# A change to a kernel

A Trainium2 kernel in raw Bass for eight cores. Each change is traced through the code before it is run; then its result is given, and at the end why.

## The inputs

From the reference program:

~~~python
kernel_name = 'mk_recurrent_d1_jaxref_1024_19e06c'
def setup_inputs(seed: int = 0):
    np.random.seed(seed)
    _w = jnp.asarray
    def _L0_attn_setup():
        import jax, jax.numpy as jnp
        import numpy as np
        EMBED_DIM = 1024
        NUM_HEADS = 16
        CONTEXT = 250
        MAX_PERIOD = 10000.0
        HEAD_DIM = EMBED_DIM // NUM_HEADS
        def _apply_rope(q, k):
            B, H, T, D = q.shape
            ds = jnp.arange(D // 2, dtype=jnp.float32)
            freqs = jnp.exp(ds * (-np.log(MAX_PERIOD) * 2.0 / D))
            ts = jnp.arange(T, dtype=jnp.float32)
            ang = ts[:, None] * freqs[None, :]
            cos = jnp.cos(ang)
            sin = jnp.sin(ang)
            def rot(x):
                xr = x.reshape(B, H, T, D // 2, 2)
                xa, xb = (xr[..., 0], xr[..., 1])
                ya = xa * cos - xb * sin
                yb = xa * sin + xb * cos
                return jnp.stack([ya, yb], axis=-1).reshape(B, H, T, D)
            return (rot(q), rot(k))
        key = jax.random.key(seed)
        k1, k2, k3 = jax.random.split(key, 3)
        B, T = (2, 2048)
        query = jax.random.normal(k1, (B, T, EMBED_DIM), jnp.float32)
        in_proj_w = jax.random.normal(k2, (3 * EMBED_DIM, EMBED_DIM), jnp.float32) * EMBED_DIM ** (-0.5)
        out_proj_w = jax.random.normal(k3, (EMBED_DIM, EMBED_DIM), jnp.float32) * EMBED_DIM ** (-0.5)
        return {'query': query, 'in_proj_w': in_proj_w, 'out_proj_w': out_proj_w}
    _L0_attn_in = _L0_attn_setup()
    def _L0_ffn_setup():
        import jax, jax.numpy as jnp
        import numpy as np
        import math
        D_IN = 1024
        FEATURES = (4096, 4096, 1024)
        BATCH, SEQ = (8, 2048)
        def _conn_dense(kernel_bool, x):
            w = jnp.where(kernel_bool, jnp.float32(1.0), jnp.float32(-1.0))
            return x @ w
        key = jax.random.key(seed)
        kx, kk0, kk1, kk2 = jax.random.split(key, 4)
        x = jax.random.normal(kx, (BATCH, SEQ, D_IN), dtype=jnp.float32)
        k0 = jax.random.randint(kk0, (2 * D_IN, FEATURES[0]), 0, 2).astype(jnp.bool_)
        k1 = jax.random.randint(kk1, (FEATURES[0], FEATURES[1]), 0, 2).astype(jnp.bool_)
        k2 = jax.random.randint(kk2, (FEATURES[1], FEATURES[2]), 0, 2).astype(jnp.bool_)
        s0 = jnp.asarray(1.0 / math.sqrt(2 * D_IN), dtype=jnp.float32)
        s1 = jnp.asarray(1.0 / math.sqrt(FEATURES[0]), dtype=jnp.float32)
        s2 = jnp.asarray(1.0 / math.sqrt(FEATURES[1]), dtype=jnp.float32)
        return {'x': x, 'k0': k0, 'k1': k1, 'k2': k2, 's0': s0, 's1': s1, 's2': s2}
    _L0_ffn_in = _L0_ffn_setup()
    _d = {
        "L0_attn_query": _L0_attn_in["query"],
        "L0_attn_in_proj_w": _L0_attn_in["in_proj_w"],
        "L0_attn_out_proj_w": _L0_attn_in["out_proj_w"],
        "L0_ffn_k0": _L0_ffn_in["k0"],
        "L0_ffn_k1": _L0_ffn_in["k1"],
        "L0_ffn_k2": _L0_ffn_in["k2"],
        "L0_ffn_s0": _L0_ffn_in["s0"],
        "L0_ffn_s1": _L0_ffn_in["s1"],
        "L0_ffn_s2": _L0_ffn_in["s2"],
    }
    _x0 = _d["L0_attn_query"]
    _d["L0_attn_query"] = jax.random.normal(jax.random.fold_in(jax.random.key(seed), 1), (8, 2048, 1024), dtype=_x0.dtype)
    del _x0
    return _d
~~~

## The kernel

This version passes the check below. Parts that the changes do not touch are left out, as marked.

~~~python
import numpy as np
import ml_dtypes
import concourse.bass as bass
import concourse.mybir as mybir
from concourse.bass_utils import run_bass_kernel_spmd
F32 = mybir.dt.float32
F16 = mybir.dt.float16
BF16 = mybir.dt.bfloat16
F8 = mybir.dt.float8e4
U8 = mybir.dt.uint8
U16 = mybir.dt.uint16
U32 = mybir.dt.uint32
AF = mybir.ActivationFunctionType
ALU = mybir.AluOpType
T_SEQ = 2048
DM = 1024
NB = 4
NR = 7
NSG = 8
WARM = 96
WARM_LN = 10
NEG_BIG = -1.0e30
H2_SCALE = 2.0 ** -9
# ... lines 24 to 29 stand in the diff
M1, M6, M2, M7, M5, M4, M3 = range(7)
HF = 16 * 256
F2_PRODUCTS = [("M1", (0, 2), True), ("M2", (0, 2), False), ("M6", (1, 4), True), ("M7", (1, 4), False),
               ("M4", (1, 4), False), ("M5", (3, 5), True), ("M3", (3, 5), False)]
F1_, F2_, F6_, F7_, F4_, F5_, F3_ = range(7)
OUT_PLAIN = [(0, 0), (1, 0), (2, 0), (3, 0), (0, 1), (1, 1), (2, 1), (3, 1)]
OUT_ORDER = [(0, 0), (1, 0), (2, 0), (3, 0), (2, 1), (3, 1), (0, 1), (1, 1)]
OP_BANK = [6, 7, 0, 2, 1, 4, 6, 7]
# ... lines 38 to 52 left out
def build_nc():
# ... lines 54 to 56 left out
    dk0a = nc.dram_tensor("k0a", [8, 128, 4096], U8, kind="ExternalInput")
# ... lines 58 to 65 left out
    dout = nc.dram_tensor("out", [T_SEQ, DM], F32, kind="ExternalOutput")
# ... lines 67 to 77 left out
    ring = [sbuf(f"ring{i}", [128, 4096], U8) for i in range(NR)]
# ... lines 79 to 100 left out
    gb = [sbuf(f"g{i}", [128, 512], F32) for i in range(2)]
    ob = [sbuf(f"ob{i}", [128, 512], F32) for i in range(4)]
    q1, u2, u3, c22, c21, c12 = gb + ob
# ... lines 104 to 108 left out
    s1, s2, s3, s4 = (at_h1(name, form, 0, [128, 4096], F16)
                      for name, form in (("s1", H11), ("s2", H21), ("s3", H22), ("s4", T4)))
    y1 = at_h1("y1", T2, 0, [128, 1024], F32)
    y2 = at_h1("y2", T2, 1, [128, 1024], F32)
# ... lines 113 to 119 left out
    fin = sbuf("fin", [128, 1], F32)
# ... lines 121 to 124 left out
    ps = [nc.alloc_psum_tensor(f"ps{i}", [128, 512], F32) for i in range(8)]
    def sem(name):
        return nc.alloc_semaphore(name)
    s_x = [sem(f"dma_x{i}") for i in range(5)]
# ... lines 129 to 132 left out
    s_R = [sem(f"dma_ring{i}") for i in range(NR)]
    s_RC = [sem(f"dma_ring_cast{i}") for i in range(NR)]
    s_st = [sem(f"dma_ring_store{i}") for i in range(NR)]
# ... lines 136 to 138 left out
    s_k0b = [sem(f"dma_k0b{i}") for i in range(4)]
    s_ob = [sem(f"dma_ob{i}") for i in range(4)]
    s_out = [sem(f"dma_out{i}") for i in range(4)]
# ... lines 142 to 150 left out
    p_op = sem("pe_outproj")
# ... lines 152 to 174 left out
    v_w1 = sem("dve_w1_forms")
# ... lines 176 to 182 left out
    p_f2 = sem("pe_f2_product")
    a_y1 = sem("act_f2_first")
    a_silu = sem("act_silu")
    v_S = sem("dve_h2_forms")
    v_y2 = sem("dve_f2_y2")
    v_y3 = sem("dve_f2_y3")
    v_f21 = sem("dve_f2_c21")
    v_f22 = sem("dve_f2_c22")
    v_f12 = sem("dve_f2_c12")
# ... lines 192 to 199 left out
    v_mul = sem("dve_prod")
    v_out = sem("dve_out")
# ... lines 202 to 208 left out
    def pf2(b, q, i):
        return 14 * (b - 1) + 2 * q + i + 1
    def w2_done(b, q, i):
        return 8 + 6 * (b - 1) + 2 * (F1_, F2_, F3_).index(q) + i + 1
    def out_order(b):
        return OUT_ORDER if b else OUT_PLAIN
    def pw(b, s, j):
        return 7 * (NSG * b + s) + j + 1
    def f0_tile(t):
        return t // 4 * 2 + t % 4 // 2 + t % 2 * 16
# ... lines 219 to 225 stand in the diff
            if g in (3, 7):
                entries += [(b, "v", g // 4 * 2), (b, "v", g // 4 * 2 + 1)]
        for s in range(NSG):
            if b == 0:
                entries += [(0, "A11", s), (0, "A21", s), (0, "A22", s), (0, "A12", s)]
            else:
                entries += [(b, "w1", 7 * s + j) for j in range(7)]
        if b == 0:
            for half in range(2):
                entries += [(b, "w2", 4 * half + kg) for kg in range(3)]
                entries += [(b, "wo", 2 * half), (b, "wo", 2 * half + 1), (b, "w2", 4 * half + 3)]
        else:
            entries += [(b, "g2", 2 * q + i) for q in (F1_, F2_, F6_) for i in range(2)]
            entries += [(b, "wo", 0), (b, "wo", 1)]
            entries += [(b, "g2", 2 * q + i) for q in (F7_, F4_, F5_) for i in range(2)]
            entries += [(b, "wo", 2), (b, "wo", 3)]
            entries += [(b, "g2", 2 * F3_ + i) for i in range(2)]
    at = {key: n for n, key in enumerate(entries)}
    def wp_index(kind, i):
        return {"qk": i if i < 4 else i + 2, "v": 4 + i if i < 2 else 8 + i, "wo": 12 + i}[kind]
    def cast(n):
        return entries[n][1] in ("qk", "v", "wo")
    def landed(n):
        before = [cast(m) for m in range(n % NR, n + 1, NR)]
        return (s_RC if cast(n) else s_R)[n % NR], 16 * before.count(cast(n))
    stored = ("k0a", "A11", "A21", "A22", "A12")
    n_stores = [0] * NR
    readers = []
    for n, (b, kind, i) in enumerate(entries):
        r = {
            "qk": lambda: [(p_qk, 16 * b + 2 * i + 2)],
            "v": lambda: [(p_v, 8 * b + 4 * (i // 2) + 4)],
            "wo": lambda: [(p_op, 8 * b + 4 * (i // 2) + 4)],
            "k0a": lambda: [(p_main, m0(0, 4 * i + 3) + 1)],
# ... lines 260 to 263 left out
            "A12": lambda: [(p_w1, pw(0, i, M2))],
            "w1": lambda: [(p_w1, pw(b, i // 7, i % 7))],
            "w2": lambda: [(p_kg, 3 * (i // 4) + i % 4 + 1)] if i % 4 < 3 else [(p_main, m2(i) + 1)],
            "g2": lambda: [(p_f2, pf2(b, i // 2, 1))],
        }[kind]()
        if b == 0 and kind in stored:
# ... lines 270 to 282 stand in the diff
                else:
                    yield kind, g
            if g in (3, 7):
                for tt in range(4):
                    yield "v", 4 * (g // 4) + tt
    def ln_tile(b, k, part):
        t, r = divmod(k - part, 4)
        return [4 * (b + 1) + t] if b + 1 < NB and r == 0 and t >= 0 else []
# ... lines 291 to 313 left out
    with nc.Block() as block:
        @block.sync
        def _(e):
            def load(n):
                b, kind, i = entries[n]
                if cast(n):
                    return
                if n >= NR:
                    for sem_, value in readers[n - NR]:
                        e.wait_ge(sem_, value)
                if kind == "g2" and b == 1 and i == 2 * F6_:
                    e.wait_ge(s_stT1, 32)
                    e.wait_ge(s_stT, 96)
                src = {
                    "g2": lambda: {F1_: dk2.ap()[i % 2], F2_: dk2.ap()[2 + i % 2], F3_: dk2.ap()[6 + i % 2],
                                   F5_: dw2.ap()[0, i % 2], F6_: dw2.ap()[1, i % 2], F7_: dw2.ap()[2, i % 2],
                                   F4_: dw2.ap()[3, i % 2]}[i // 2],
                    "k0a": lambda: dk0a.ap()[i], "w0": lambda: dw0.ap()[i],
                    "A11": lambda: dk1.ap()[i, 0], "A21": lambda: dk1.ap()[i, 1],
                    "A22": lambda: dk1.ap()[i, 2], "A12": lambda: dk1.ap()[i, 3],
                    "w1": lambda: dw1.ap()[i // 7, i % 7], "w2": lambda: dk2.ap()[i],
                }[kind]()
                e.dma_start(ring[n % NR][:], src).then_inc(s_R[n % NR], 16)
            def store(n):
                b, kind, i = entries[n]
                src = ring[n % NR][:]
                if kind == "k0a":
                    e.wait_ge(v_w0, 3 * i + 3)
                    e.dma_start(dw0.ap()[i], src).then_inc(s_st[n % NR], 16)
                elif kind == "A11":
                    e.wait_ge(v_w1, w1(i, W_A11))
                    e.dma_start(dw1.ap()[i, M1], src).then_inc(s_st[n % NR], 16)
                elif kind == "A22":
                    e.wait_ge(v_w1, w1(i, W_A22))
                    e.dma_start(dw1.ap()[i, M4], src).then_inc(s_st[n % NR], 16)
                elif kind == "A12":
                    e.wait_ge(v_w1, w1(i, W_A12))
                    e.dma_start(dw1.ap()[i, M2], src).then_inc(s_st[n % NR], 16)
                elif kind == "A21":
                    e.wait_ge(v_w1, w1(i, W_S3))
                    e.dma_start(dw1.ap()[i, M7], src).then_inc(s_st[n % NR], 16)
            def store_S1_S2(s):
                e.wait_ge(v_w1, w1(s, W_S1))
# ... lines 357 to 362 left out
            def store_rest(s):
                for kind in ("A21", "A22", "A12"):
                    store(at[0, kind, s])
                store_S4(s)
            def store_out(b, n0, n1):
                for n in range(n0, n1):
                    tt, half = out_order(b)[n]
                    e.wait_ge(v_out, 8 * b + n + 1)
                    rows = slice(b * 512 + tt * 128, b * 512 + (tt + 1) * 128)
                    e.dma_start(dout.ap()[rows, half * 512:half * 512 + 512], ob[tt][:]).then_inc(s_out[tt], 16)
# ... lines 373 to 390 left out
            def load_x(b, j):
                if j or b:
                    e.wait_ge(v_xn, 4 * (b + 1) + j)
                row = (b + 1) * 512 + j * 128
                e.dma_start(xb[:], dx.ap()[row:row + 128, :]).then_inc(s_x[4], 16)
            for t in range(4):
                e.dma_start(xb0[t][:], dx.ap()[t * 128:(t + 1) * 128, :]).then_inc(s_x[t], 16)
# ... lines 398 to 401 left out
            def load_k0b(g):
                if g >= 4:
                    e.wait_ge(v_w0, 3 * (g - 4) + 2)
                e.dma_start(k0b[g % 4][:], dk0b.ap()[g]).then_inc(s_k0b[g % 4], 16)
            for n, (b, kind, i) in enumerate(entries):
# ... lines 407 to 412 left out
                if kind == "A12" and i:
                    store(at[0, "A11", i - 1])
                    store_S1_S2(i - 1)
                if b == 0 and n >= LAG and kind in ("qk", "k0a", "v"):
                    store(n - LAG)
                if b == 0 and kind == "w2":
                    if i == 0:
                        store(at[0, "A11", NSG - 1])
                        store_S1_S2(NSG - 1)
                        store_rest(NSG - 1)
                if b == 1 and kind == "w0" and i == 0:
                    for k in range(NR):
# ... lines 425 to 429 left out
                if kind == "w1" and i % 14 == 7 and b + 1 < NB:
# ... lines 431 to 434 left out
                if kind == "k0a":
                    load_k0b(i)
                if kind == "k0a" and i == 0:
                    load_tables(0)
                if kind == "k0a" and i == 5:
# ... lines 440 to 442 left out
                if kind == "w0":
                    if i == 0:
                        load_tables(b)
                    if i == 1 and b > 1:
                        store_out(b - 1, 4, 6)
                    if i == 3:
                        store_out(b - 1, 6 if b > 1 else 4, 8)
                if kind == "w2" and i == 7:
                    store_out(0, 0, 4)
                if kind == "g2" and i == 2 * F5_ + 1:
# ... lines 453 to 461 stand in the diff
                b, kind, i = entries[n]
# ... lines 463 to 472 stand in the diff
                        load_cast(n)
                for half in range(2):
                    load_cast(at[b, "wo", 2 * half])
                    load_cast(at[b, "wo", 2 * half + 1])
                    for tt, _ in out_order(b)[4 * half:4 * half + 4]:
                        if half == 0 and b == 0:
                            e.wait_ge(p_kg, 2)
                        elif half == 0:
                            e.wait_ge(a_rl, 3 * NSG * (b + 1))
                            e.wait_ge(p_f2, pf2(b, F2_, 1))
                        else:
                            e.wait_ge(s_out[tt], 16 * (2 * b + half))
                        rows = slice(b * 512 + tt * 128, b * 512 + (tt + 1) * 128)
                        e.dma_start(ob[tt][:], dx.ap()[rows, half * 512:half * 512 + 512]).then_inc(s_ob[tt], 16)
        @block.tensor
        def _(e):
            bank_free = {}
            def wait_bank(bk):
                if bk in bank_free:
                    e.wait_ge(*bank_free[bk])
            def ln_transposes(t, bk):
                e.wait_ge(v_xn, t + 1)
                wait_bank(bk)
                for c in range(8):
                    ins = e.transpose(ps[bk][:].bitcast(F16)[:, c * 128:(c + 1) * 128],
                                      xr[t % 2][:, c * 128:(c + 1) * 128], ident[:])
                ins.then_inc(p_xT, 1)
                bank_free[bk] = (a_xT, t + 1)
            def scores(b, p):
                c, i = divmod(p, 4)
                n = 32 * b + p
                for hh in range(2):
                    bk = 2 + 2 * (n % 2) + hh
                    wait_bank(bk)
                    o = hh * 64
                    for buf, kcol, scol, w in key_parts(b, i):
                        ins = e.matmul(ps[bk][:, scol:scol + w],
# ... lines 510 to 512 left out
                    ins.then_inc(p_sc, 1)
                    bank_free[bk] = (v_ttr, 2 * n + hh + 1)
            def prob_transposes(b, p):
# ... lines 516 to 520 left out
                for hh in range(2):
                    for o in range(f, 384, 128):
                        ins = e.transpose(ps[6][:].bitcast(F16)[:, hh * 384 + o:hh * 384 + o + 128],
                                          Pb[n % 2][:, hh * 384 + o:hh * 384 + o + 128], ident[:])
                ins.then_inc(p_pt, 1)
                bank_free[6] = (a_pt, n + 1)
            def attend(b, p):
# ... lines 528 to 535 left out
                for o in range(f, 384, 128):
                    kt = 4 * b + i - 2 + o // 128
                    for hh in range(2):
                        h = 2 * c + hh
                        ins = e.matmul(ps[7][hh * 64:hh * 64 + 64, i * 128:(i + 1) * 128],
# ... lines 541 to 543 left out
                ins.then_inc(p_av, 1)
                if i == 3:
                    bank_free[7] = (a_av, 8 * b + c + 1)
            def outproj(b, n):
                tt, half = out_order(b)[n]
                bk = OP_BANK[n] if b else 4 + tt
                if n % 4 == 0:
                    e.wait_ge(a_av, 8 * b + 8)
                    e.wait_ge(*landed(at[b, "wo", 2 * half]))
                    e.wait_ge(*landed(at[b, "wo", 2 * half + 1]))
                wait_bank(bk)
                for c in range(8):
                    w = ring[at[b, "wo", 2 * half + c // 4] % NR][:].bitcast(BF16)
                    ins = e.matmul(ps[bk][:], aT[:, c * 512 + tt * 128:c * 512 + tt * 128 + 128],
                                   w[:, c % 4 * 512:c % 4 * 512 + 512], start=c == 0, stop=c == 7)
                ins.then_inc(p_op, 1)
                bank_free[bk] = (v_mul, 8 * b + n + 1)
            def third_layer_0(b):
                for half in range(2):
                    for kg in range(4):
                        j = 4 * half + kg
                        e.wait_ge(v_w2, j + 1)
                        if half == 0 and kg < 2:
                            done = 4 * kg + 4
                            e.wait_ge(a_c11, done)
                            e.wait_ge(a_rl, 3 * done)
                        w = ring[at[0, "w2", j] % NR][:].bitcast(F8)
                        for tt in range(4):
                            if kg == 0:
                                wait_bank(tt)
                            for kc in range(8):
                                k = 8 * kg + kc
                                ins = e.matmul(ps[tt][:], h2[:, k * 512 + tt * 128:k * 512 + tt * 128 + 128],
                                               w[:, kc * 512:kc * 512 + 512], start=k == 0, stop=k == 31)
                            if kg == 3:
                                ins.then_inc(p_main, 1)
                                bank_free[tt] = (a_main, m2(4 * half + tt) + 1)
                            elif tt == 3:
                                ins.then_inc(p_kg, 1)
                        if half == 0 and kg == 1:
                            for p in range(28, 32):
                                attend(0, p)
# ... lines 586 to 594 stand in the diff
                            e.wait_ge(v_w2, w2_done(b, q, 1))
                        elif i == 0:
                            e.wait_ge(*landed(at[b, "g2", 2 * q]))
                            e.wait_ge(*landed(at[b, "g2", 2 * q + 1]))
                        if opens:
                            wait_bank(bk)
                        if q == F1_:
                            e.wait_ge(a_c11, NSG * (b + 1))
                        elif q == F2_:
                            e.wait_ge(a_y1, n2 + 1)
                            e.wait_ge(a_rl, 3 * NSG * (b + 1) - 1)
                            bank_free[bk] = (a_silu, 8 * (b - 1) + i + 1)
                        elif q == F6_:
                            e.wait_ge(v_S, 4 * (b - 1) + 2)
                        elif q == F7_:
                            e.wait_ge(v_S, 4 * (b - 1) + 3)
                            e.wait_ge(v_y2, n2 + 1)
                        elif q == F4_:
                            e.wait_ge(v_y3, n2 + 1)
                            bank_free[bk] = (v_f21, n2 + 1)
                        elif q == F3_:
                            e.wait_ge(v_S, 4 * (b - 1) + 4)
                            e.wait_ge(v_f22, n2 + 1)
                            bank_free[bk] = (v_f12, n2 + 1)
                        for kc in range(16):
                            w = ring[at[b, "g2", 2 * q + kc // 8] % NR][:].bitcast(F8)
                            col = kc * 256 + i * 128
                            if q == F1_:
                                lhs = h2[:, kc * 512 + i * 128:kc * 512 + i * 128 + 128]
                            elif q == F2_:
                                lhs = h2[:, (16 + kc) * 512 + i * 128:(16 + kc) * 512 + i * 128 + 128]
                            elif q == F4_:
                                lhs = h2[:, (16 + kc) * 512 + 256 + i * 128:(16 + kc) * 512 + 256 + i * 128 + 128]
                            else:
                                lhs = {F6_: s2, F7_: s3, F5_: s1, F3_: s4}[q][:, col:col + 128]
                            ins = e.matmul(ps[bk][:], lhs, w[:, kc % 8 * 512:kc % 8 * 512 + 512],
                                           start=opens and kc == 0, stop=kc == 15, skip_group_check=not opens)
                        ins.then_inc(p_f2, 1)
# ... lines 633 to 642 left out
            for i in range(WARM):
                e.transpose(ps[7][:].bitcast(F16)[:, 0:128], ident[:], ident[:])
            for t in range(4):
                ln_transposes(t, t)
                for i in range(WARM_LN):
                    e.transpose(ps[7][:].bitcast(F16)[:, 0:128], ident[:], ident[:])
            for b in range(NB):
# ... lines 650 to 654 left out
                for kind, j in phase_a(b):
                    if kind == "f":
                        bk = j % 3
                        wait_bank(bk)
                        n = at[b, "w0" if b else "k0a", j // 4]
# ... lines 660 to 664 left out
                        w = ring[n % NR][:].bitcast(F8)
                        for kc in range(8):
                            col = (j % 4 * 8 + kc) * 128
                            ins = e.matmul(ps[bk][:], w[:, col:col + 128], xn[:, kc * 512:kc * 512 + 512],
                                           start=kc == 0, stop=kc == 7)
                        ins.then_inc(p_main, 1)
                        bank_free[bk] = (a_main, m0(b, j) + 1)
                    elif kind == "v":
                        half, tt = divmod(j, 4)
                        bk = 6 + tt % 2
                        wait_bank(bk)
                        if tt == 0:
                            e.wait_ge(*landed(at[b, "v", 2 * half]))
                            e.wait_ge(*landed(at[b, "v", 2 * half + 1]))
                        for kc in range(8):
                            w = ring[at[b, "v", 2 * half + kc // 4] % NR][:].bitcast(BF16)
                            ins = e.matmul(ps[bk][:], xn[:, kc * 512 + tt * 128:kc * 512 + tt * 128 + 128],
                                           w[:, kc % 4 * 512:kc % 4 * 512 + 512], start=kc == 0, stop=kc == 7)
                        ins.then_inc(p_v, 1)
                        bank_free[bk] = (a_v, 8 * b + j + 1)
                    else:
                        isk = kind == "k"
                        bk = 4 + isk
                        wait_bank(bk)
# ... lines 689 to 692 left out
                        for kc in range(8):
                            col = (isk * 8 + kc) * 128
                            ins = e.matmul(ps[bk][:], w[:, col:col + 128],
                                           xn[:, kc * 512:kc * 512 + 512], start=kc == 0, stop=kc == 7)
                        ins.then_inc(p_qk, 1)
                        bank_free[bk] = (v_rope, 16 * b + 2 * j + isk + 1)
                e.wait_ge(v_rope, 16 * b + 16)
                for s in range(NSG):
                    n1 = NSG * b + s
                    for q in range(224):
                        j, ab, kc = q // 32, q % 32 // 16, q % 16
                        name, which, opens, form = PRODUCTS[j]
                        bk = f1_bank(s, which)
# ... lines 706 to 716 left out
                        if ab == 0 and kc == 0:
# ... lines 718 to 721 left out
                            elif j == M1:
                                e.wait_ge(v_w1, w1(s, W_A11))
# ... lines 724 to 727 left out
                            elif j == M2:
                                e.wait_ge(v_w1, w1(s, W_A12))
                                w = ring[at[0, "A12", s] % NR][:].bitcast(F8)
                            elif j == M7:
                                e.wait_ge(v_w1, w1(s, W_S3))
                                w = ring[at[0, "A21", s] % NR][:].bitcast(F8)
                            elif j == M5:
                                e.wait_ge(v_w1, w1(s, W_S1))
                                w = wS1[s % 2][:].bitcast(F8)
                            elif j == M4:
                                e.wait_ge(v_w1, w1(s, W_A22))
# ... lines 739 to 764 left out
                        ins = e.matmul(ps[bk][:, ab * 256:ab * 256 + 256],
# ... lines 766 to 769 left out
                        if ab == 1 and kc == 15:
                            ins.then_inc(p_w1, 1)
# ... lines 772 to 775 left out
        def _(e):
            def ln_inv(t):
# ... lines 778 to 781 left out
                e.activation(lnst[:, o + 15:o + 16], lnst[:, o + 14:o + 15], AF.Exp, scale=-0.5).then_inc(a_inv, 1)
# ... lines 783 to 801 left out
            def f1_q1(b, s):
# ... lines 803 to 806 left out
                elif b:
                    e.wait_ge(v_out, 8 * b)
                e.copy(q1[:], ps[f1_bank(s, 0)][:]).then_inc(a_q1, 1)
            def f1_c11(b, s):
                e.wait_ge(p_w1, pw(b, s, M2))
                e.activation(h2_half(s, 0, 0), pair(ps[f1_bank(s, 0)]), AF.Relu, scale=sg[:, 1:2]).then_inc(a_c11, 1)
            def f1_relu(b, s, which, ready, kh, nh):
                e.wait_ge(ready, NSG * b + s + 1)
                e.activation(h2_half(s, kh, nh), pair(which), AF.Relu, scale=sg[:, 1:2]).then_inc(a_rl, 1)
            def exps(b, p):
# ... lines 817 to 820 left out
                for hh in range(2):
                    e.wait_ge(v_ttr, 2 * n + hh + 1)
                    cs = slice(hh * 384 + f, hh * 384 + 384)
                    col = 2 * (n % 2) + hh
                    e.activation(Pb[n % 2][:, cs], Tb[n % 2][:, cs], AF.Exp, bias=mng[:, col:col + 1], scale=-1.0,
                                 accum_out=sums[:, col:col + 1]).then_inc(a_exp, 1)
            def normalise(b, p):
# ... lines 828 to 831 left out
                e.activation(pr, pr, AF.Copy, scale=rec[:, 2 * (n % 2):2 * (n % 2) + 1]).then_inc(a_p, 1)
            def form_S2(s, half):
                cols = slice(2048 * half, 2048 * half + 2048)
                e.wait_ge(v_w1, w1(s, W_Y))
# ... lines 836 to 840 left out
            def form_S4(s, half):
                z = wS4[s % 2][:, 2048 * half:2048 * half + 2048]
                e.wait_ge(v_w1, w1(s, W_Z))
                e.activation(z.bitcast(F8), z, AF.Copy, bias=-4.0, scale=2.0, saturate=False).then_inc(a_S4, 1)
# ... lines 845 to 861 left out
            def av_evict(b, c):
                e.wait_ge(p_av, 32 * b + 4 * c + 4)
                e.copy(aT[:, c * 512:(c + 1) * 512], ps[7][:]).then_inc(a_av, 1)
# ... lines 865 to 871 left out
            for b in range(NB):
                for kind, j in phase_a(b):
                    if kind == "f":
# ... lines 875 to 880 left out
                        e.activation(dst, pair(ps[j % 3]), AF.Relu, scale=sg[:, 0:1]).then_inc(a_main, 1)
                    elif kind == "v":
                        half, tt = divmod(j, 4)
# ... lines 884 to 887 left out
                        e.copy(vv[b % 2][:, tt * 1024 + half * 512:tt * 1024 + half * 512 + 512],
                               ps[6 + tt % 2][:]).then_inc(a_v, 1)
# ... lines 890 to 935 left out
                f1_relu(b, NSG - 1, c12, v_c12, 0, 1)
                if b:
                    for i in range(2):
                        cols = slice(512 * i, 512 * i + 512)
                        e.wait_ge(p_f2, pf2(b, F1_, i))
# ... lines 941 to 947 stand in the diff
                            e.wait_ge(v_w3, 7 * i + 3)
                            e.activation(wU[i][:].bitcast(F8), wQ[i][:], AF.Copy, bias=-3.0, scale=2.0,
                                         saturate=False).then_inc(a_T2, 1)
                        for i in range(2):
                            e.wait_ge(v_w3, 2 * i + 16)
                            e.activation(wQ[i][:].bitcast(F8), wQ[i][:], AF.Copy, bias=-4.0, scale=2.0,
# ... lines 954 to 958 left out
                    if b == 0:
                        src = ps[n % 4][:]
                        e.wait_ge(p_main, m2(n) + 1)
                    elif n < 2:
                        src = ps[F2_PRODUCTS[F2_][1][n]][:]
                        e.wait_ge(p_f2, pf2(b, F2_, n))
# ... lines 965 to 967 left out
                    elif n < 6:
                        src = y3[:, cols]
                        e.wait_ge(v_f22, n2 + 1)
                    else:
                        src = y2[:, cols]
                        e.wait_ge(v_f12, n2 + 1)
# ... lines 974 to 979 stand in the diff
            def ln_stat(t, buf, dma, count):
                o = 16 * (t % 2)
                e.wait_ge(dma, count)
                if t >= 2:
                    e.wait_ge(a_inv, t - 1)
# ... lines 985 to 1000 left out
            def conv0(g):
                n = at[0, "k0a", g]
                ka, kb = ring[n % NR], k0b[g % 4]
                e.wait_ge(s_k0b[g % 4], 16 * (g // 4 + 1))
                e.tensor_scalar(kb[:].bitcast(U32), kb[:].bitcast(U32), 0x01010101, None,
                                op0=ALU.bitwise_xor).then_inc(v_w0, 1)
                e.wait_ge(*landed(n))
                e.wait_ge(v_w0, 3 * g + 1)
                e.tensor_add(ka[:].bitcast(U16), ka[:].bitcast(U16), kb[:].bitcast(U16)).then_inc(v_w0, 1)
                e.wait_ge(v_w0, 3 * g + 2)
                e.tensor_scalar(ka[:].bitcast(U32), ka[:].bitcast(U32), 6, 0xC0C0C0C0, op0=ALU.logical_shift_left,
                                op1=ALU.bitwise_xor).then_inc(v_w0, 1)
            def w1_step(s, step):
                a, c, d, b = (ring[at[0, k, s] % NR][:] for k in ("A11", "A21", "A22", "A12"))
# ... lines 1015 to 1022 left out
                if step == W_X1:
                    e.wait_ge(*landed(at[0, "A21", s]))
                    e.wait_ge(*landed(at[0, "A22", s]))
                    if s >= 2:
                        e.wait_ge(p_w1, pw(0, s - 2, M5))
                        e.wait_ge(s_stS1[s % 2], 16 * (s // 2))
                    ins = add(x1, c, d)
                elif step == W_NA:
                    e.wait_ge(*landed(at[0, "A11", s]))
                    if s >= 2:
                        e.wait_ge(p_w1, pw(0, s - 2, M3))
# ... lines 1034 to 1040 stand in the diff
                    ins = bits(x1, 6, 0xC0C0C0C0)
                elif step == W_NC:
                    e.wait_ge(v_w1, w1(s, W_X1))
                    ins = bits(c, 0, 0x01010101)
                elif step == W_X3:
                    e.wait_ge(v_w1, w1(s, W_NC))
                    ins = add(c, a, c)
                elif step == W_S3:
                    e.wait_ge(v_w1, w1(s, W_X3))
                    ins = bits(c, 6, 0xC0C0C0C0)
                elif step == W_A11:
                    e.wait_ge(v_w1, w1(s, W_X3))
                    ins = bits(a, 7, 0xB8B8B8B8)
                elif step == W_A22:
                    ins = bits(d, 7, 0xB8B8B8B8)
                elif step == W_NY:
                    e.wait_ge(a_S2, 2 * s + 2)
                    ins = bits(y, 0, 0x03030303)
                elif step == W_Z:
                    e.wait_ge(*landed(at[0, "A12", s]))
                    e.wait_ge(v_w1, w1(s, W_NY))
                    ins = add(y, y, b)
                else:
                    e.wait_ge(v_w1, w1(s, W_Z))
                    ins = bits(b, 7, 0xB8B8B8B8)
                ins.then_inc(v_w1, 1)
            def weight_steps(s, *steps):
                for step in steps:
                    w1_step(s, step)
            def row_max(b, p):
# ... lines 1071 to 1074 left out
                for hh in range(2):
                    col = 2 * (n % 2) + hh
                    e.wait_ge(p_sc, 2 * n + hh + 1)
                    e.tensor_tensor_reduce(Tb[n % 2][:, hh * 384 + f:hh * 384 + 384],
                                           ps[2 + 2 * (n % 2) + hh][:, f:384], mask[:, f:384], scale=-0.125,
                                           scalar=3.0e38, op0=ALU.add, op1=ALU.min,
                                           accum_out=mng[:, col:col + 1]).then_inc(v_ttr, 1)
# ... lines 1082 to 1093 left out
            def conv2(kind, b, j):
                n = at[b, kind, j]
                w = ring[n % NR][:].bitcast(U32)
# ... lines 1097 to 1132 left out
            def h2_forms(b, *forms):
# ... lines 1134 to 1137 left out
                for form in forms:
# ... lines 1139 to 1142 left out
                    elif form == 2:
                        e.wait_ge(v_S, 4 * (b - 1) + 1)
                        e.tensor_sub(f(s2), f(s1), a(0, 0)).then_inc(v_S, 1)
                    elif form == 3:
                        e.tensor_sub(f(s3), a(0, 0), a(0, 1)).then_inc(v_S, 1)
# ... lines 1148 to 1159 stand in the diff
                if b:
                    e.wait_ge(a_silu, 8 * (b - 1) + n + 1)
                else:
                    e.wait_ge(a_main, m2(n) + 1)
                e.wait_ge(p_op, gn + 1)
                s = ps[OP_BANK[n] if b else 4 + tt]
                e.tensor_mul(gb[n % 2][:], gb[n % 2][:], s[:]).then_inc(v_mul, 1)
                e.wait_ge(s_ob[tt], 16 * (2 * b + half + 1))
                e.wait_ge(v_mul, gn + 1)
                e.tensor_add(ob[tt][:], gb[n % 2][:], ob[tt][:]).then_inc(v_out, 1)
# ... lines 1170 to 1182 left out
            def f1_u2(b, s):
# ... lines 1184 to 1186 left out
                e.tensor_add(u2[:], ps[f1_bank(s, 1)][:], q1[:]).then_inc(v_u2, 1)
            def f1_u3(b, s):
                e.wait_ge(p_w1, pw(b, s, M7))
                e.tensor_add(u3[:], ps[f1_bank(s, 1)][:], q1[:]).then_inc(v_u3, 1)
            def f1_c22(b, s):
# ... lines 1192 to 1196 left out
                e.tensor_add(c22[:], ps[f1_bank(s, 0)][:], u3[:]).then_inc(v_c22, 1)
            def f1_c21(b, s):
# ... lines 1199 to 1202 left out
                e.tensor_add(c21[:], ps[f1_bank(s, 1)][:], q1[:]).then_inc(v_c21, 1)
            def f1_c12(b, s):
# ... lines 1205 to 1208 left out
                e.tensor_add(c12[:], ps[f1_bank(s, 0)][:], u2[:]).then_inc(v_c12, 1)
            def rope(b, g, isk, own):
                n = 16 * b + 2 * g + isk
                dst = kT[b % 2] if isk else qT
                bank = ps[4 + isk]
# ... lines 1214 to 1217 left out
                e.stream_shuffle(sw[:], bank[:], swmask).then_inc(v_own, 1)
                e.tensor_mul(tr[:], bank[:], cosb[:]).then_inc(v_own, 1)
# ... lines 1220 to 1222 left out
                e.tensor_add(dst[:, g * 512:(g + 1) * 512], tr[:], sw[:]).then_inc(v_rope, 1)
                return own + 3
            e.memset(eps[:], 1e-5).then_inc(v_own, 1)
            own += 1
            own = ln_stat(0, xb0[0], s_x[0], 16)
            for t in range(1, 4):
# ... lines 1229 to 1234 stand in the diff
            e.wait_ge(v_own, own)
            e.tensor_scalar_add(sg[:], sg[:], -1.0).then_inc(v_own, 1)
            own += 1
            e.wait_ge(v_own, own)
            e.tensor_mul(sab[:], sg[:], sc[:]).then_inc(v_own, 1)
            own += 1
            e.wait_ge(v_own, own)
            e.tensor_scalar(fin[:], sc[:, 2:3], sab[:, 1:2], sab[:, 0:1], op0=ALU.mult, op1=ALU.mult).then_inc(v_own, 1)
            own += 1
            e.wait_ge(v_own, own)
            e.tensor_scalar_mul(fin[:], fin[:], 8.0 / H2_SCALE).then_inc(v_own, 1)
            own += 1
# ... lines 1247 to 1253 stand in the diff
                    for k in (0, 1):
                        e.wait_ge(s_stS1[k], 16 * 4)
# ... lines 1256 to 1267 stand in the diff
                    w1_step(0, W_A22)
                    e.wait_ge(s_mask, 16)
                else:
                    for tt in range(4):
                        e.wait_ge(s_out[tt], 16 * 2 * b)
                for k in range(16):
# ... lines 1274 to 1279 left out
                        f1_u3(b, s)
                    for p in (2 * k, 2 * k + 1):
                        normalise(b, p)
                    for t in ln_tile(b, k, 2):
                        ln_norm(t, xb)
                    if b == 0 and s == 0 and k == 0:
# ... lines 1286 to 1301 stand in the diff
                    for t in ln_tile(b, k, 1):
                        own = ln_stat(t, xb, s_x[4], 16 * (t - 3))
                if b == 0:
                    conv2("w2", 0, 0)
                    conv2("w2", 0, 1)
# ... lines 1307 to 1309 left out
                    for n in range(8):
                        if n == 4:
                            w2_sums()
                        output(0, n)
                else:
                    conv2("g2", b, 2 * F1_)
                    conv2("g2", b, 2 * F1_ + 1)
                    f1_c12(b, NSG - 1)
                    conv2("g2", b, 2 * F2_)
                    conv2("g2", b, 2 * F2_ + 1)
                    h2_forms(b, 1, 2, 3)
                    f2_sum(b, y2, F6_, y1, a_y1, v_y2)
                    h2_forms(b, 4)
                    output(b, 0)
                    output(b, 1)
                    f2_sum(b, y3, F7_, y1, a_y1, v_y3)
                    f2_sum(b, y1, F4_, y1, a_y1, v_f21)
                    output(b, 2)
                    output(b, 3)
                    f2_sum(b, y3, F5_, y3, v_y3, v_f22)
                    conv2("g2", b, 2 * F3_)
# ... lines 1331 to 1339 stand in the diff
          L0_ffn_k0, L0_ffn_k1, L0_ffn_k2, L0_ffn_s0, L0_ffn_s1, L0_ffn_s2):
    x = np.ascontiguousarray(np.asarray(L0_attn_query, np.float32))
    win = np.asarray(L0_attn_in_proj_w, np.float32)
    wout = np.asarray(L0_attn_out_proj_w, np.float32)
    wqk = win[:2048].reshape(2, 8, 128, 8, 128).transpose(1, 4, 0, 3, 2).reshape(8, 128, 2048)
# ... lines 1345 to 1358 left out
    shared = dict(wp=wp, k0a=k0_layout(k0[:1024]), k0b=k0_layout(k0[1024:]), k1=k1, k2=k2,
# ... lines 1360 to 1373 left out
~~~

## The check

Each version is built for the chip and then run in the instruction-level simulator with its race detector on. The run must end, and the outputs must be finite and agree with the reference within bounds. A version can fail by a data race, a semaphore race, a deadlock, NaN or inf, wrong values, a read of memory that it has not written, or a refusal by the build. The simulator fills memory that was never written with NaN and refuses most reads of bytes that still belong to an earlier tile.

## Change 1, to the kernel above

~~~diff
--- before.py
+++ after.py
@@ -24,6 +24,7 @@
 QK_SPLIT = "q k f f f f".split()
 QK_MIXED = "f f q f f k".split()
 QK_LAST = "f q k f f f".split()
+QK_FIRST = ["f f f f q k".split(), "f f q f f k".split()]
 H11, T1, H21, H22, T2, T3, T4 = range(7)
 PRODUCTS = [("M1", 0, True, H11), ("M6", 1, True, T2), ("M2", 0, False, H21), ("M7", 1, False, T3),
             ("M5", 0, True, T1), ("M4", 1, False, T4), ("M3", 0, False, H22)]
@@ -219,7 +220,9 @@
     entries = []
     for b in range(NB):
         for g in range(8):
-            if b == 0:
+            if b == 0 and g < 2:
+                entries += [(0, "k0a", g), (0, "qk", g)]
+            elif b == 0:
                 entries += [(0, "qk", g), (0, "k0a", g)]
             else:
                 entries += [(b, "w0", g), (b, "qk", g)]
@@ -270,13 +273,13 @@
             n_stores[n % NR] += 1
             r.append((s_st[n % NR], 16 * n_stores[n % NR]))
         readers.append(r)
-    (W_X1, W_NA, W_Y, W_S1, W_NC, W_X3, W_S3, W_A11, W_A22, W_NY, W_Z, W_A12) = range(12)
+    (W_NA, W_X1, W_Y, W_NC, W_X3, W_A11, W_S1, W_S3, W_A22, W_NY, W_Z, W_A12) = range(12)
     def w1(s, step):
         return 12 * s + step + 1
     def phase_a(b):
         for g in range(8):
             t = 4 * g
-            for kind in QK_SPLIT if b == 0 else QK_LAST if g == 7 else QK_MIXED:
+            for kind in (QK_FIRST + 6 * [QK_SPLIT])[g] if b == 0 else QK_LAST if g == 7 else QK_MIXED:
                 if kind == "f":
                     yield "f", t
                     t += 1
@@ -453,9 +456,15 @@
                     store_out(b, 0, 2)
                 if kind == "g2" and i == 2 * F3_ + 1:
                     store_out(b, 2, 4)
-            store_out(NB - 1, 4, 8)
-            for tt in range(4):
-                e.wait_ge(s_out[tt], 16 * 2 * NB)
+            store_out(NB - 1, 4, 7)
+            tt = OUT_ORDER[7][0]
+            for h in range(2):
+                e.wait_ge(v_out, 8 * NB + h)
+                row, col = (NB - 1) * 512 + tt * 128, 512 + 256 * h
+                e.dma_start(dout.ap()[row:row + 128, col:col + 256],
+                            ob[tt][:, 256 * h:256 * h + 256]).then_inc(s_out[tt], 16)
+            for t in range(4):
+                e.wait_ge(s_out[t], 16 * (2 * NB + (t == tt)))
         @block.gpsimd
         def _(e):
             def load_cast(n):
@@ -463,10 +472,9 @@
                 if n >= NR:
                     for sem_, value in readers[n - NR]:
                         e.wait_ge(sem_, value)
-                elif i:
-                    e.wait_ge(s_k0b[i - 1], 16)
+                else:
+                    e.wait_ge(s_k0b[i if i < 2 else i - 1], 16)
                 e.dma_start(ring[n % NR][:].bitcast(BF16), dwp.ap()[wp_index(kind, i)]).then_inc(s_RC[n % NR], 16)
-            e.wait_ge(s_x[0], 16)
             for b in range(NB):
                 for n in range(at[b, "qk", 0], at[b, "v", 3] + 1):
                     if cast(n):
@@ -586,9 +594,22 @@
                         if kg == 2:
                             for tt in range(4):
                                 outproj(0, 4 * half + tt)
+            def last_tile():
+                bk = F2_PRODUCTS[F3_][1][1]
+                for h in range(2):
+                    for kc in range(16):
+                        w = ring[at[NB - 1, "g2", 2 * F3_ + kc // 8] % NR][:].bitcast(F8)
+                        col = kc % 8 * 512 + 256 * h
+                        ins = e.matmul(ps[bk][:, 256 * h:256 * h + 256], s4[:, kc * 256 + 128:kc * 256 + 256],
+                                       w[:, col:col + 256], start=False, stop=kc == 15, skip_group_check=True)
+                    ins.then_inc(p_f2, 1)
             def third_layer(b):
                 for q, (name, banks, opens) in enumerate(F2_PRODUCTS):
                     for i in range(2):
+                        if b == NB - 1 and q == F3_ and i == 1:
+                            e.wait_ge(v_f22, 2 * (b - 1) + 2)
+                            last_tile()
+                            continue
                         n2 = 2 * (b - 1) + i
                         bk = banks[i]
                         if q in (F1_, F2_, F3_):
@@ -941,7 +962,7 @@
                         e.copy(y1[:, cols], ps[F2_PRODUCTS[F1_][1][i]][:]).then_inc(a_y1, 1)
                 else:
                     av_evict(b, 7)
-                for n in range(8):
+                for n in range(7 if b == NB - 1 else 8):
                     gn = 8 * b + n
                     if b == 0 and n == 4:
                         for i in range(2):
@@ -974,6 +995,11 @@
                     if gn >= 2:
                         e.wait_ge(v_out, gn - 1)
                     e.activation(gb[n % 2][:], src, AF.Silu, scale=fin[:]).then_inc(a_silu if b else a_main, 1)
+            e.wait_ge(v_out, 8 * NB - 2)
+            for h in range(2):
+                e.wait_ge(v_f12, 2 * (NB - 1) + h)
+                e.activation(gb[1][:, 256 * h:256 * h + 256], y2[:, 512 + 256 * h:768 + 256 * h], AF.Silu,
+                             scale=fin[:]).then_inc(a_silu, 1)
         @block.vector
         def _(e):
             own = 0
@@ -1034,7 +1060,7 @@
                         e.wait_ge(s_stS4[s % 2], 16 * (s // 2))
                     ins = e.tensor_scalar(y.bitcast(U32), a.bitcast(U32), 0x01010101, None, op0=ALU.bitwise_xor)
                 elif step == W_Y:
-                    e.wait_ge(v_w1, w1(s, W_NA))
+                    e.wait_ge(v_w1, w1(s, W_X1))
                     ins = add(y, y, x1)
                 elif step == W_S1:
                     e.wait_ge(v_w1, w1(s, W_Y))
@@ -1148,12 +1174,27 @@
                     else:
                         e.wait_ge(v_S, 4 * (b - 1) + 2)
                         e.tensor_sub(f(s4), a(1, 0), f(s2)).then_inc(v_S, 1)
-            def f2_sum(b, out, q, other, ready, done):
-                for i in range(2):
+            def f2_sum(b, out, q, other, ready, done, tiles=(0, 1)):
+                for i in tiles:
                     cols = slice(512 * i, 512 * i + 512)
                     e.wait_ge(p_f2, pf2(b, q, i))
                     e.wait_ge(ready, 2 * (b - 1) + i + 1)
                     e.tensor_add(out[:, cols], ps[F2_PRODUCTS[q][1][i]][:], other[:, cols]).then_inc(done, 1)
+            def last_output():
+                bank, tt = F2_PRODUCTS[F3_][1][1], OUT_ORDER[7][0]
+                for h in range(2):
+                    e.wait_ge(p_f2, pf2(NB - 1, F3_, 1) + h)
+                    e.tensor_add(y2[:, 512 + 256 * h:768 + 256 * h], ps[bank][:, 256 * h:256 * h + 256],
+                                 y2[:, 512 + 256 * h:768 + 256 * h]).then_inc(v_f12, 1)
+                e.wait_ge(p_op, 8 * NB)
+                e.wait_ge(s_ob[tt], 16 * 2 * NB)
+                for h in range(2):
+                    g = gb[1][:, 256 * h:256 * h + 256]
+                    o = ob[tt][:, 256 * h:256 * h + 256]
+                    e.wait_ge(a_silu, 8 * (NB - 1) + h)
+                    e.tensor_mul(g, g, ps[OP_BANK[7]][:, 256 * h:256 * h + 256]).then_inc(v_mul, 1)
+                    e.wait_ge(v_mul, 8 * NB + h)
+                    e.tensor_add(o, g, o).then_inc(v_out, 1)
             def output(b, n):
                 tt, half = out_order(b)[n]
                 gn = 8 * b + n
@@ -1229,6 +1270,7 @@
                 own = ln_stat(t, xb0[t], s_x[t], 16)
                 ln_norm(t - 1, xb0[t - 1])
             ln_norm(3, xb0[3])
+            conv0(0)
             e.wait_ge(s_sc, 16)
             e.tensor_scalar(sg[:], sc[:], 0.0, 2.0, op0=ALU.is_ge, op1=ALU.mult).then_inc(v_own, 1)
             own += 1
@@ -1247,7 +1289,7 @@
             e.wait_ge(v_own, own)
             e.tensor_scalar_mul(sg[:, 0:1], sg[:, 0:1], 0.5).then_inc(v_scal, 1)
             e.tensor_scalar_mul(sg[:, 1:2], sg[:, 1:2], H2_SCALE).then_inc(v_scal, 1)
-            conv0(0)
+            conv0(1)
             for b in range(NB):
                 e.wait_ge(s_tab, 32 * (b + 1))
                 if b == 1:
@@ -1256,12 +1298,12 @@
                 for kind, j in phase_a(b):
                     if kind in "qk":
                         own = rope(b, j, int(kind == "k"), own)
-                        if kind == "k" and b == 0 and j < 7:
+                        if b == 0 and (kind == "q" and j == 1 or kind == "k" and 2 <= j < 7):
                             conv0(j + 1)
                         if kind == "k" and j:
                             h1_forms(b, j - 1)
                 if b == 0:
-                    for step in (W_X1, W_NA, W_Y, W_S1, W_NC, W_X3, W_S3, W_A11):
+                    for step in (W_NA, W_X1, W_Y, W_NC, W_X3, W_A11, W_S1, W_S3):
                         w1_step(0, step)
                 h1_forms(b, 7)
                 if b == 0:
@@ -1286,16 +1328,16 @@
                         weight_steps(0, W_NY, W_Z, W_A12)
                     if k % 2 == 0:
                         if b == 0 and s + 1 < NSG:
-                            weight_steps(s + 1, W_X1, W_NA, W_Y)
+                            weight_steps(s + 1, W_NA, W_X1, W_Y)
                         f1_u2(b, s)
                         if b == 0 and s + 1 < NSG:
-                            weight_steps(s + 1, W_S1, W_NC)
+                            weight_steps(s + 1, W_NC, W_X3)
                     else:
                         if b == 0 and s + 1 < NSG:
-                            weight_steps(s + 1, W_X3, W_S3)
+                            weight_steps(s + 1, W_A11, W_S1)
                         f1_c22(b, s)
                         if b == 0 and s + 1 < NSG:
-                            weight_steps(s + 1, W_A11, W_A22)
+                            weight_steps(s + 1, W_S3, W_A22)
                         f1_c21(b, s)
                         if b == 0 and s + 1 < NSG:
                             weight_steps(s + 1, W_NY, W_Z, W_A12)
@@ -1331,9 +1373,14 @@
                     conv2("g2", b, 2 * F3_ + 1)
                     output(b, 4)
                     output(b, 5)
-                    f2_sum(b, y2, F3_, y2, v_y2, v_f12)
-                    output(b, 6)
-                    output(b, 7)
+                    if b < NB - 1:
+                        f2_sum(b, y2, F3_, y2, v_y2, v_f12)
+                        output(b, 6)
+                        output(b, 7)
+                    else:
+                        f2_sum(b, y2, F3_, y2, v_y2, v_f12, (0,))
+                        output(b, 6)
+                        last_output()
     mybir.codegen_inst_isa_subclasses(nc)
     return nc
 def _prep(L0_attn_query, L0_attn_in_proj_w, L0_attn_out_proj_w,
~~~

### Trace

1. Diff, in order.
 - QK_FIRST and `entries`: for b=0, g<2 the order is k0a, qk. This moves ring slots, `s_R`/`s_RC`/`s_st` counts and readers.
 - W_ enumeration: a new order for the twelve DVE steps counted by `v_w1`.
 - `phase_a(0)`: g=0 is f f f f q k, g=1 is f f q f f k.
 - SP tail: output tile 7 stored as two column halves; `v_out`, `s_out`.
 - GpSimd: `s_x[0]` wait dropped, `s_k0b` waits changed.
 - PE: `last_tile` splits F3, i=1, b=3 into two 256-column halves of one bank; `p_f2`.
 - ACT: Silu of tile 7 in halves; `v_f12`, `a_silu`, `gb[1]`.
 - DVE: W_Y waits on W_X1; `f2_sum` gains `tiles`; `last_output`; `conv0(0)`, `conv0(1)` and `conv0(2)` move; weight steps are reordered.

2. Ring indices. New: k0a0=0, qk0=1, k0a1=2, qk1=3, qk2=4, k0a2=5, qk3=6, k0a3=7, v0=8, v1=9; from 4 on nothing moves. `at`, `landed`, `readers` and `n_stores` are all computed from `entries`. k0a3 (n=7) now waits on readers[0]: `p_main` for f tiles 0..3 and the store of k0a0. Can SP block on a store it has not yet issued? The store comes from `store(n - LAG)`; LAG's value is left out, and so is the relative place of load and store. In the old order load(20), A11, needed store(13), which the printed call issues at n=13+LAG, and those kinds end at 19. That points to LAG at most 6, so store(0) comes by n=6. It needs `v_w0`≥3, that is `conv0(0)`, which needs only k0a0 and k0b0. No cycle shows.

3. GpSimd. qk0, qk1, qk2, qk3 wait on s_k0b[0], [1], [1], [2] at 16. `load_k0b(g)` for g<4 has no wait, and those four loads are at n=0, 2, 5, 7. qk3 needs k0b2, issued at n=5. v1 (n=9) waits on f tiles 4..7 and the k0a1 store, both before any v tile. The dropped `s_x[0]` wait guarded no bytes of the first ring loads. Closed.

4. conv0 and phase a. DVE runs conv0(0), scalars, conv0(1), then q0, k0, q1, conv0(2), k1, h1_forms(0,0), q2, k2, conv0(3), ..., k6, conv0(7). The indices run 0..7 in order, so `3 * g + 3` counts hold. PE g=0 needs conv0(0), g=1 conv0(1), g=2's f tiles conv0(2), which follows q1; q1 is in g=1. conv0(3) needs n=7, freed after f3. No cycle.

5. Do early f tiles read something unready? `xn` now feeds f first at b=0. Blocks b≥1 already begin with f under QK_MIXED, but the wait for `a_xT` would be in left-out lines (650 to 654 or 660 to 664). The Relu reads `sg`, now written after conv0(0); `v_scal` is incremented for it, and its wait is left out as well. Neither supports a finding.

6. Weight steps. The call order for s=0 is NA, X1, Y, NC, X3, A11, S1, S3, A22, NY, Z, A12; for s+1 it is NA X1 Y / NC X3 / A11 S1 / S3 A22 / NY Z A12. Both equal the enumeration, so `12 * s + step + 1` is true at each wait.
 - Y reads y (NA) and x1 (X1): `w1(s, W_X1)` covers both counts.
 - NC overwrites c after X1 read it: its W_X1 wait.
 - A11 overwrites a after X3 read it: its W_X3 wait.
 - S1 overwrites x1 after Y: waits W_Y.
 - S3 waits W_X3; A22's d was read by X1, already waited for.
 - PE and stores wait on named steps (A11, S1, S3, A22, A12), which follow the enumeration.
 The cross-block waits of NA (M3 of s-2) and X1 (M5 of s-2) stay in the same group before `f1_u2`. Closed.

7. Tail counts, b=3. `pf2(3, F3_, 1)` = 28+12+1+1 = 42; halves give 42, 43, and DVE waits 42, 43. `v_f12`: tile 0 gives 5, halves 6, 7; ACT waits 6, 7. `a_silu`: n=6 gives 23, halves 24, 25; DVE waits 24, 25. `v_mul` after n=6 is 31, then 32, 33 as waited. `v_out` likewise; SP waits 32, 33. `s_out[1]` ends at 16*9, the others at 16*8. `s_ob[1]` 128 equals 16*(2*3+1+1). ACT's `v_out` ≥30 frees gb[1] from n=5. All agree.

8. `y2` tile 1: `last_output` drops the wait on `v_y2`. PE's F7, i=1 waited `v_y2` ≥6 and its `p_f2` was waited for by DVE, so the order is carried over. Conversion and v_S waits of F3 were made at i=0 with the same values; `v_f22` ≥6 is kept. Bank 5 holds M5 with bits set, so `start=False` adds.

9. `continue` skips what follows in the i loop; lines 633 to 642 are left out, so whether an outproj call sits inside it is unseen. Entries place wo 2,3 before F3, and `output(b, 4)` precedes the F3 sum, which fits outproj after F5.

10. Bank 5 between halves. PE issues, with no wait between them, 16 matmuls to `ps[bk][:, 0:256]`, `ins.then_inc(p_f2, 1)` (42), then 16 matmuls to `ps[bk][:, 256:512]` (43). DVE after `e.wait_ge(p_f2, pf2(NB - 1, F3_, 1) + h)` with h=0, value 42, runs `e.tensor_add(... ps[bank][:, 0:256] ...)`. What orders this read of bank 5 against h=1's writes to bank 5? The read needs only 42; the writes wait on nothing from DVE. The bytes are disjoint, but 256 fp32 columns of each half lie in one 2 KiB bank, on all four quadrants. The Trainium skill's PSUM page says a TensorE write with a VectorE read on one bank and quadrant collides even at disjoint columns, is not arbitrated, and must be guarded by bank.

11. Can timing separate them? DVE first does tile 0's sum, `output(b, 6)` with its ACT wait, a multiply and an add: perhaps 2 to 3 µs after F3 i=0. By the TensorE page, 16 matmuls of 256 columns take about 1.7 µs warm, so h=1 spans about 1.7 to 3.5 µs. The read falls inside or near that window; nothing forces it out. Every earlier printed partial read in the third layer (y1 before F2, y2 before F7, y3 before F4, the F5 sum before F3, through `a_y1`, `v_y2`, `v_y3`, `v_f22`) makes PE wait before the bank is written again; here that wait is absent.

12. Other half accesses: gb[1], y2 and ob halves are SBUF with disjoint columns and semaphores per half. `ps[OP_BANK[7]]` (bank 7) is read after `p_op` ≥32, its last writer. Clean.

13. Weighing: counts, weight reorder and ring moves close. The one unordered pair is PE's second half against DVE's read of the first in bank 5, a bank conflict. It remains possible that the detector judges by bytes only, in which case the version would pass. The forecast is a PSUM bank conflict in `last_tile` / `last_output`.

Verdict before the run: it fails with a data race (chance of passing: 36 in 100).

### Result

The version failed with a data race.

~~~text
PsumBankConflict: PSUM bank conflict (core 0): DVE READ(ps5) and the earlier PE WRITE(ps5) both use PSUM bank 5, partitions 0-31, and nothing orders them: the earlier instruction is PE instruction #11544 and engine DVE is only synchronized with PE instructions through #11528.
Prior Instruction I-14205 :  PE Matmult out=[dt.float32@ps5_set+256:[[512, 128], [1, 256]]] in=[dt.float8e4@ring2_set+3840:[[4096, 128], [1, 256]], dt.float16@s4_86_set+3968:[[4096, 128], [1, 128]]] start_tensor_calc=False stop_tensor_calc=True tile_size=(128, 128) tile_position=(0, 0)  update:S[pe_f2_product]++1
Current Instruction I-19666 : DVE TensorTensor out=[dt.float32@y2_88_set+512:[[1024, 128], [1, 256]]] in=[dt.float32@ps5_set:[[512, 128], [1, 256]], dt.float32@y2_88_set+512:[[1024, 128], [1, 256]]] op=AluOpType.add  update:S[dve_f2_c12]++1
~~~

## Trying a fix

Step 10 found it: PE instruction #11544 ends the h=1 matmuls of last_tile, while the DVE READ(ps5) waited only for p_f2 42, hence #11528. PE must wait for that read, which raises v_f12 to 6, before its second half writes bank 5.

~~~diff
--- before.py
+++ after.py
@@ -598,4 +598,6 @@
                 bk = F2_PRODUCTS[F3_][1][1]
                 for h in range(2):
+                    if h:
+                        e.wait_ge(v_f12, 2 * (NB - 1))
                     for kc in range(16):
                         w = ring[at[NB - 1, "g2", 2 * F3_ + kc // 8] % NR][:].bitcast(F8)
~~~

v_f12 reaches 5 with tile 0 and 6 only with the h=0 read, so bank 5 is quiet before h=1. The risk is a cycle: DVE reaches that read after output(b, 6), which needs p_op 31. The message shows DVE synchronized only through #11528 after that wait, so outproj 6 precedes h=1. The halves of y2, gb[1] and ob use disjoint columns. A second fault hidden so far is the remaining doubt. Chance of passing: 90 in 100.

The patched version passed the check.

The run confirms that making PE wait for `v_f12` 6 orders the second half after the h=0 read; the patched version was not run on a chip. It cures the fault and keeps both halves. It gives up the overlap of the h=1 matmuls with that read and with the work before it, `output(b, 6)` included. Moving the h=0 add ahead of `output(b, 6)` would free PE earlier in program order; that is untested.

## Why change 1 failed

The deciding rule, which the Trainium skill's PSUM page gives, goes by bank and 32-partition quadrant, not by columns. Before the change, F3's second tile was one full-width product, and `f2_sum` waited for its count before reading. A chip would be exposed too: the page reports a hardware error and mostly wrong reader data when such accesses overlap. Whether they overlap in this kernel was not run.

The trace in hindsight. The forecast was right. Step 10 decided it, with writes that "wait on nothing from DVE". The result settles step 13's doubt that the detector might judge "by bytes only"; it judges by bank and partitions. The counts of step 7 and "bank 7" for `OP_BANK[7]` in step 12 hold.

Step 2 inferred LAG, and steps 5 and 9 met left-out lines. The patched version's run ended without a deadlock, which fits step 9's reading of where the output projection stands. Step 11's durations were estimates and were not needed.

To carry over. When a matmul tile is split into column halves so that another engine can read the first half early, check that both halves do not share a PSUM bank and a 32-partition quadrant. If they do, either the read must wait for the second half's last write there, or the second half's writes must wait for the read.
